# A change to a kernel

A Trainium2 kernel in raw Bass. Each change is traced through the code before it is run; then its result is given, and at the end why.

## The inputs

The reference program's inputs, by name, type and shape:

~~~text
L0_attn_x: float32 [4, 512, 128]
L0_attn_Wq: float32 [128, 128]
L0_attn_bq: float32 [128]
L0_attn_Wk: float32 [128, 128]
L0_attn_bk: float32 [128]
L0_attn_Wv: float32 [128, 128]
L0_attn_bv: float32 [128]
L0_ffn_W_enc: float32 [128, 256]
L0_ffn_b_enc: float32 [256]
L0_ffn_W_s2c: float32 [256, 64]
L0_ffn_b_s2c: float32 [64]
L0_ffn_Wr: float32 [64, 8]
L0_ffn_br: float32 [8]
L0_ffn_W1: float32 [8, 64, 128]
L0_ffn_b1: float32 [8, 128]
L0_ffn_W2: float32 [8, 128, 64]
L0_ffn_b2: float32 [8, 64]
L0_ffn_W_c2s: float32 [64, 256]
L0_ffn_b_c2s: float32 [256]
L0_ffn_W_dec: float32 [256, 128]
L0_ffn_b_dec: float32 [128]
L0_ffn_ln_g: float32 [128]
L0_ffn_ln_b: float32 [128]
~~~

## The kernel

This version passes the check below. Parts that the changes do not touch are left out, as marked.

~~~python
from contextlib import ExitStack
import concourse.bass as bass
from concourse import mybir
ALU = mybir.AluOpType
ACT = mybir.ActivationFunctionType
AX_X = mybir.AxisListType.X
F32 = mybir.dt.float32
F32R = mybir.dt.float32r
BF16 = mybir.dt.bfloat16
U32 = mybir.dt.uint32
P = 128
EPS = 1e-5
# ... lines 13 to 18 left out
):
    B, S, D = x.shape
    H = W_enc.shape[1]
    M = W_s2c.shape[1]
# ... lines 23 to 28 stand in the diff
    R_Q, R_K, R_ENC, R_C2S, R_B1 = 0, 1, 2, 2 + HC, 2 + 2 * HC
    R_S2C = R_B1 + E
    ROWS = R_S2C + 1
    x_dram = x.rearrange("b (p t) d -> b p t d", t=T)
    out_dram = out.rearrange("b (p t) d -> b p t d", t=T)
    with ExitStack() as ctx:
        def sb(name, shape, dt=F32):
            return ctx.enter_context(nc.sbuf_tensor(name, shape, dt))
        def psum(name):
            return ctx.enter_context(nc.psum_tensor(name, [P, 512], F32))
        def sem(name):
            return ctx.enter_context(nc.semaphore(name))
        ident = sb("ident", [P, P])
# ... lines 42 to 48 stand in the diff
        bv_all = sb("bv_all", [P, D])
        bias_rows = sb("bias_rows", [ROWS, P])
        bias_cols = sb("bias_cols", [P, ROWS])
        bias_half = sb("bias_half", [P, 2 * HC])
        bq_scaled = sb("bq_scaled", [P, 1])
        w_enc = sb("w_enc", [P, H])
        w_s2c_raw = sb("w_s2c_raw", [P, HC, M])
        w_s2c = sb("w_s2c", [P, HC, 2, M])
# ... lines 57 to 69 left out
        w_c2s_hi = sb("w_c2s_hi", [P, H], F32R)
        w_c2s_lo = sb("w_c2s_lo", [P, H], F32R)
        w_dec_raw = sb("w_dec_raw", [P, HC, D])
        w_dec = sb("w_dec", [P, HC, D])
# ... lines 74 to 81 left out
        x_in = sb("x_in", [P, B, T, D])
        x_mid = sb("x_mid", [P, B, T, D])
        x_out = sb("x_out", [P, B, T, D])
        xn = sb("xn", [P, 2, T, D])
# ... lines 86 to 90 left out
        prob_sum = sb("prob_sum", [P, 2, T])
        probs = sb("probs", [P, 2, T, S])
        probsT = sb("probsT", [P, 2, T, T, P])
        attn = sb("attn", [P, 2, T, D])
        hn = sb("hn", [P, 2, T, D])
        hT = sb("hT", [P, 2, S])
        spikes = sb("spikes", [P, 2, HC, S])
# ... lines 98 to 113 left out
        moe_parts = sb("moe_parts", [P, 2, S], F32R)
        spikes2 = sb("spikes2", [P, 2, HC, S])
        z1 = sb("z1", [P, 2, T, D])
        z = sb("z", [P, 2, T, D])
        zn = sb("zn", [P, 2, T, D])
        LN_X, LN_ATT, LN_MID, LN_DEC, LN_Z = range(5)
        stats = sb("stats", [P, 5, 2, T, 6])
        mean_var = sb("mean_var", [P, 5, 2, T, 2])
# ... lines 122 to 142 stand in the diff
        d_qkv = sem("d_qkv")
        d_rows = sem("d_rows")
# ... lines 145 to 153 left out
        d_out = sem("d_out")
        g_zero = sem("g_zero")
        g_const = sem("g_const")
# ... lines 157 to 169 stand in the diff
        pe_bcont = sem("pe_bcont")
        pe_bdec = sem("pe_bdec")
# ... lines 172 to 177 left out
        pe_o = sem("pe_o")
# ... lines 179 to 188 left out
        a_q = sem("a_q")
        a_k = sem("a_k")
        a_exp = sem("a_exp")
        a_pT = sem("a_pT")
        a_hT = sem("a_hT")
        a_enc = sem("a_enc")
        a_cont = sem("a_cont")
        a_e2 = sem("a_e2")
        a_h = sem("a_h")
        a_c2s = sem("a_c2s")
# ... lines 199 to 204 left out
        v_bdec = sem("v_bdec")
        v_stats = [sem(f"v_stats{n}") for n in range(5)]
        v_mv = [sem(f"v_mv{n}") for n in range(5)]
        v_xn = sem("v_xn")
# ... lines 209 to 214 stand in the diff
        v_logit = sem("v_logit")
        v_top = sem("v_top")
# ... lines 217 to 219 left out
        v_gated = sem("v_gated")
# ... lines 221 to 224 left out
        v_z1 = sem("v_z1")
        v_z = sem("v_z")
        v_zn = sem("v_zn")
        v_out = sem("v_out")
        block = ctx.enter_context(nc.Block())
        @block.sync
        def _(sp):
            def row(vec, n=1):
                return vec.rearrange("(a d) -> a d", a=n)
            sp.dma_start(x_in[:, 0], x_dram[0]).then_inc(d_x[0], 16)
            sp.dma_start(wq[:, :], Wq).then_inc(d_qkv, 16)
            sp.dma_start(bias_rows[R_Q:R_Q + 1, :], row(bq)).then_inc(d_rows, 16)
            sp.dma_start(bias_rows[R_K:R_K + 1, :], row(bk)).then_inc(d_rows, 16)
            sp.dma_start(wk[:, :], Wk).then_inc(d_qkv, 16)
            sp.dma_start(bias_rows[R_ENC:R_ENC + HC, :], row(b_enc, HC)).then_inc(d_rows, 16)
            sp.dma_start(bias_rows[R_C2S:R_C2S + HC, :], row(b_c2s, HC)).then_inc(d_rows, 16)
            sp.dma_start(bias_rows[R_B1:R_B1 + E, :], b1).then_inc(d_rows, 16)
            for half in range(2):
                sp.dma_start(bias_rows[R_S2C:R_S2C + 1, half * M:(half + 1) * M], row(b_s2c)).then_inc(d_rows, 16)
            sp.dma_start(wv[:, :], Wv).then_inc(d_qkv, 16)
            sp.dma_start(bv_all[:, :], bv.partition_broadcast(P)).then_inc(d_qkv, 16)
            sp.dma_start(x_in[:, 1], x_dram[1]).then_inc(d_x[1], 16)
            sp.dma_start(w_s2c_raw[:, :, :], W_s2c.rearrange("(c p) m -> p c m", p=P)).then_inc(d_s2c, 16)
            for half in range(2):
                sp.dma_start(w1_raw[half * M:(half + 1) * M], W1.rearrange("e m h -> m e h")).then_inc(d_w1, 16)
            sp.dma_start(w_enc[:, :], W_enc).then_inc(d_enc, 16)
            sp.dma_start(w_r[:, :], Wr).then_inc(d_router, 16)
            sp.dma_start(br_all[:, :], br.partition_broadcast(P)).then_inc(d_router, 16)
            sp.dma_start(b2_all[:, :], b2.rearrange("e m -> (e m)").partition_broadcast(P)).then_inc(d_b2, 16)
            sp.dma_start(w2[:, :, :], W2.rearrange("e h m -> h e m")).then_inc(d_w2, 16)
            sp.dma_start(w_dec_raw[:, :, :], W_dec.rearrange("(c p) d -> p c d", p=P)).then_inc(d_dec, 16)
            sp.dma_start(b_dec_row[:, :], row(b_dec)).then_inc(d_dec, 16)
            for half in range(2):
                sp.dma_start(w_c2s_raw[half * M:(half + 1) * M], W_c2s).then_inc(d_c2s, 16)
            sp.dma_start(x_in[:, 2], x_dram[2]).then_inc(d_x[2], 16)
            sp.dma_start(g_all[:, :], ln_g.partition_broadcast(P)).then_inc(d_ln, 16)
# ... lines 261 to 269 stand in the diff
            nc.gpsimd.memset(warm[:, :], 0.0).then_inc(g_warm, 1)
            nc.gpsimd.memset(minus_half[:, :], -0.5).then_inc(g_const, 1)
# ... lines 272 to 298 stand in the diff
            nc.gpsimd.memset(b_dec_stack[:, :], 0.0).then_inc(g_zero_rows, 1)
            nc.gpsimd.memset(b2_stack[:, :], 0.0).then_inc(g_zero_rows, 1)
            for e in range(E):
# ... lines 302 to 320 stand in the diff
                act.wait_ge(pe_xnT, b + 1)
                nc.scalar.activation(xnT[:, b % 2], ps_a[:, :], ACT.Identity).then_inc(a_xnT, 1)
            def q_out(b):
                act.wait_ge(pe_q, b + 1)
                nc.scalar.activation(qT[:, b % 2], ps_a[:, :], ACT.Identity, bias=bq_scaled[:, :],
                                     scale=SCALE).then_inc(a_q, 1)
            def k_out(b):
                act.wait_ge(pe_k, b + 1)
                nc.scalar.activation(kT[:, b % 2], ps_a[:, :], ACT.Identity,
                                     bias=bias_cols[:, R_K:R_K + 1]).then_inc(a_k, 1)
            def exps(b, t):
                act.wait_ge(v_max, T * b + t + 1)
                nc.scalar.activation(probs[:, b % 2, t], ps_s[t % 2][:, :], ACT.Exp, bias=neg_max[:, b % 2, t:t + 1],
                                     accum_out=prob_sum[:, b % 2, t:t + 1]).then_inc(a_exp, 1)
            def pT_out(b, t):
                act.wait_ge(pe_pT, T * b + t + 1)
                nc.scalar.activation(probsT[:, b % 2, t], ps_t[:, :].rearrange("p (k q) -> p k q", k=T),
                                     ACT.Identity).then_inc(a_pT, 1)
            def hT_out(b):
                act.wait_ge(pe_hT, b + 1)
# ... lines 341 to 347 stand in the diff
                if b == 0:
                    act.wait_ge(v_bcont, 1)
                nc.scalar.activation(cont[:, b % 2], slot(F_CONT)[:, :], ACT.Identity,
                                     bias=b_cont[:, :]).then_inc(a_cont, 1)
# ... lines 352 to 354 left out
            def relu(b, e):
                act.wait_ge(pe_h, E * b + e + 1)
                if e == 0 and b >= 1:
                    act.wait_ge(pe_y, T * b)
                nc.scalar.activation(hidden[:, e], slot(F_H + e)[:, :], ACT.Relu,
# ... lines 360 to 379 stand in the diff
            act.wait_ge(v_bias2, 3)
            q_out(0)
            xnT_out(1)
            exps(0, 0)
            pT_out(0, 0)
            q_out(1)
            exps(0, 1)
            pT_out(0, 1)
            exps(0, 2)
            k_out(1)
            pT_out(0, 2)
# ... lines 391 to 442 stand in the diff
                pe.wait_ge(v_xn, T * (b + 1))
                if b == 0:
                    pe.wait_ge(g_const, 2)
# ... lines 446 to 452 stand in the diff
            def project_q(b):
# ... lines 454 to 456 left out
                nc.tensor.matmul(ps_a[:, :], wq[:, :], xnT[:, b % 2], start=True, stop=True).then_inc(pe_q, 1)
            def project_k(b):
                if b >= 1:
                    pe.wait_ge(a_q, b + 1)
                nc.tensor.matmul((ps_a if b else ps_s[1])[:, :], wk[:, :], xnT[:, b % 2],
                                 start=True, stop=True).then_inc(pe_k, 1)
            def project_v(b):
                if b >= 1:
                    pe.wait_ge(a_k, b)
                for t in range(T):
                    mm = nc.tensor.matmul((ps_a if b else ps_t)[:, t * P:(t + 1) * P],
                                          xnT[:, b % 2, t * P:(t + 1) * P], wv[:, :], start=True, stop=True)
                mm.then_inc(pe_v, 1)
            def scores(b, t):
                if t == 0 and b == 0:
                    pe.wait_ge(a_q, 1)
                    pe.wait_ge(v_k0, 1)
                elif t == 0:
                    pe.wait_ge(a_k, b)
                if T * b + t >= 2:
                    pe.wait_ge(a_exp, T * b + t - 1)
                nc.tensor.matmul(ps_s[t % 2][:, :], qT[:, b % 2, t * P:(t + 1) * P], kT[:, b % 2],
                                 start=True, stop=True).then_inc(pe_s, 1)
            def turn_probs(b, t):
                pe.wait_ge(a_exp, T * b + t + 1)
                if T * b + t >= 1:
                    pe.wait_ge(a_pT, T * b + t)
                else:
                    pe.wait_ge(v_v, 1)
                for k in range(T):
                    mm = nc.tensor.transpose(ps_t[:, k * P:(k + 1) * P], probs[:, b % 2, t, k * P:(k + 1) * P],
                                             ident[:, :])
                mm.then_inc(pe_pT, 1)
            def attend(b, t):
# ... lines 491 to 507 stand in the diff
            def encode(b, c):
                pe.wait_ge(a_hT, b + 1)
# ... lines 510 to 524 stand in the diff
                mm.then_inc(pe_cont, 1)
            def route(b):
# ... lines 527 to 532 stand in the diff
                mm.then_inc(pe_logit, 1)
            def hidden_units(b, e):
                if e == 0:
# ... lines 536 to 543 stand in the diff
                    pe.wait_ge(a_h, E * b + e - 2)
                nc.tensor.matmul(slot(F_H + e)[:, :], w1_hi[:, e], cont_parts[:, b % 2], start=True, stop=False)
                nc.tensor.matmul(slot(F_H + e)[:, :], w1_lo[:, e], cont_parts[:, b % 2], start=False,
                                 stop=True).then_inc(pe_h, 1)
            def expert_out(b, t):
# ... lines 549 to 552 left out
                if t == T - 1:
                    pe.wait_ge(v_gated, T * b + 1)
                if t < T - 1:
                    pe.wait_ge(a_h, E * b + E - 2 + t)
                y = slot(F_Y + t)
                nc.tensor.matmul(y[:, :], ones_bf[:, :], b2_stack[:, :], start=True, stop=False)
                for e in range(E):
                    if t == 0:
                        pe.wait_ge(a_h, E * b + e + 1)
                    mm = nc.tensor.matmul(y[:, e * M:(e + 1) * M], hidden[:, e, t * P:(t + 1) * P], w2[:, e],
                                          start=False, stop=(e == E - 1))
                mm.then_inc(pe_y, 1)
            def turn_moe(b):
                pe.wait_ge(v_moe2, T * (b + 1))
                for t in range(T):
                    mm = nc.tensor.transpose(slot(F_MT)[:, t * P:(t + 1) * P],
                                             moe[:, b % 2, t].rearrange("p a m -> p (a m)"), ident[:, :])
# ... lines 570 to 580 stand in the diff
                if b == 0:
                    pe.wait_ge(v_bdec, 8)
                for t in range(T):
                    d = slot(F_DEC)[:, t * P:(t + 1) * P]
                    nc.tensor.matmul(d, ones_bf[:, :], b_dec_stack[:, :], start=True, stop=False)
                    for c in range(HC):
                        mm = nc.tensor.matmul(d, spikes2[:, b % 2, c, t * P:(t + 1) * P], w_dec[:, c],
                                              start=False, stop=(c == HC - 1))
                mm.then_inc(pe_dec, 1)
            turn_x(0)
            pe.wait_ge(d_rows, 16 * 7)
            nc.tensor.transpose(ps_o[:, 0:ROWS], bias_rows[:, :], ident[0:ROWS, 0:ROWS]).then_inc(pe_bias, 1)
            project_q(0)
            project_k(0)
            project_v(0)
            turn_x(1)
            scores(0, 0)
            scores(0, 1)
            project_q(1)
            turn_probs(0, 0)
            pe.wait_ge(g_s2c, 2)
            pe.wait_ge(g_const, 4)
            pe.wait_ge(v_bias, 1)
            for c in range(HC):
                mm = nc.tensor.matmul(ps_o[:, 0:1], w_s2c[:, c], ones[:, 0:1], start=(c == 0), stop=(c == HC - 1))
            mm.then_inc(pe_bcont, 1)
            scores(0, 2)
            pe.wait_ge(v_bcont, 1)
            attend(0, 0)
            turn_probs(0, 1)
            scores(0, 3)
            project_k(1)
            attend(0, 1)
            turn_probs(0, 2)
            project_v(1)
            attend(0, 2)
# ... lines 617 to 649 stand in the diff
                    scores(n, 3)
# ... lines 651 to 664 stand in the diff
                expert_out(b, 1)
                if more2:
                    turn_x(m)
                expert_out(b, 2)
                if more2:
                    project_q(m)
# ... lines 671 to 710 stand in the diff
                                        bv_all[:, :].unsqueeze(1).to_broadcast([P, T, D]), ALU.add).then_inc(v_v, 1)
            def row_max(b, t):
# ... lines 713 to 730 stand in the diff
                dve.wait_ge(v_hi, b + 1)
                nc.vector.tensor_tensor(cont_parts[M:P, b % 2], cont[M:P, b % 2],
                                        cont_parts[M:P, b % 2].bitcast(F32), ALU.subtract).then_inc(v_cont, 1)
            def router_top(b):
                i = b % 2
                dve.wait_ge(pe_logit, b + 1)
                nc.vector.tensor_tensor(logits[:, i], slot(F_LOGIT)[:, 0:T * E].rearrange("p (t e) -> p t e", t=T),
                                        br_all[:, :].unsqueeze(1).to_broadcast([P, T, E]), ALU.add).then_inc(v_logit, 1)
                dve.wait_ge(v_logit, b + 1)
                for t in range(T):
                    nc.vector.max(top[:, i, t], logits[:, i, t]).then_inc(v_top, 1)
                for t in range(T):
                    dve.wait_ge(v_top, T * b + t + 1)
                    nc.vector.max_index(top_no[:, i, t], top[:, i, t], logits[:, i, t]).then_inc(v_topno, 1)
                nc.vector.tensor_tensor(top_diff[:, i], top[:, i, :, 1], top[:, i, :, 0], ALU.subtract).then_inc(v_diff, 1)
            def router_gates(b):
# ... lines 747 to 765 left out
                nc.vector.tensor_tensor(gate[:, i], pick1[:, i], pick2[:, i], ALU.add).then_inc(v_gate, 2)
# ... lines 767 to 769 left out
            def combine(b, t):
# ... lines 771 to 775 left out
                nc.vector.tensor_tensor(gated[:, n % 2], slot(F_Y + t)[:, :].rearrange("p (e m) -> p e m", e=E),
                                        gate[:, b % 2, t].unsqueeze(2).to_broadcast([P, E, M]),
                                        ALU.mult).then_inc(v_gated, 1)
                if t >= 1:
                    double(b, t - 1)
                dve.wait_ge(v_gated, n + 1)
                nc.vector.tensor_reduce(moe[:, b % 2, t, 0], gated[:, n % 2].rearrange("p e m -> p m e"), AX_X,
                                        ALU.add).then_inc(v_moe, 1)
                if t == T - 1:
                    double(b, t)
            def split_moe(b):
                dve.wait_ge(pe_moeT, b + 1)
                nc.vector.tensor_copy(moe_parts[:, b % 2], slot(F_MT)[:, :]).then_inc(v_mhi, 1)
                dve.wait_ge(v_mhi, b + 1)
                nc.vector.tensor_tensor(moe_parts[M:P, b % 2], slot(F_MT)[M:P, :],
# ... lines 791 to 818 stand in the diff
            nc.vector.tensor_copy(bias_cols[:, :], ps_o[:, 0:ROWS]).then_inc(v_bias, 1)
            dve.wait_ge(v_bias, 1)
            nc.vector.tensor_scalar(bq_scaled[:, :], bias_cols[:, R_Q:R_Q + 1], SCALE, None, ALU.mult).then_inc(v_bias2, 1)
            nc.vector.tensor_scalar(bias_half[:, 0:HC], bias_cols[:, R_ENC:R_ENC + HC], 0.5, None,
                                    ALU.mult).then_inc(v_bias2, 1)
            nc.vector.tensor_scalar(bias_half[:, HC:2 * HC], bias_cols[:, R_C2S:R_C2S + HC], 0.5, None,
                                    ALU.mult).then_inc(v_bias2, 1)
# ... lines 826 to 828 left out
            nc.vector.tensor_scalar(kT[:, 0], ps_s[1][:, :], bias_cols[:, R_K:R_K + 1], None, ALU.add).then_inc(v_k0, 1)
            add_bv(0)
            row_max(0, 0)
            row_max(0, 1)
            dve.wait_ge(pe_bcont, 1)
            nc.vector.tensor_tensor(b_cont[:, :], ps_o[:, 0:1], bias_cols[:, R_S2C:R_S2C + 1], ALU.add).then_inc(
                v_bcont, 1)
            row_max(0, 2)
            dve.wait_ge(d_w1, 32)
            nc.vector.tensor_copy(w1_hi[:, :, :], w1_raw[:, :, :]).then_inc(v_w1, 1)
            row_max(0, 3)
            dve.wait_ge(v_w1, 1)
# ... lines 841 to 848 stand in the diff
                nc.vector.tensor_tensor(rest, row, hi, ALU.subtract).then_inc(s, 1)
                dve.wait_ge(s, base + 2)
                nc.vector.tensor_copy(mid, rest).then_inc(s, 1)
                dve.wait_ge(s, base + 3)
# ... lines 853 to 860 stand in the diff
            dve.wait_ge(g_zero_rows, 2)
# ... lines 862 to 867 stand in the diff
                if b == 1:
# ... lines 869 to 884 stand in the diff
                    nc.vector.tensor_copy(w_c2s_hi[:, :], w_c2s_raw[:, :]).then_inc(v_c2s, 1)
# ... lines 886 to 916 stand in the diff
        "L0_ffn_ln_g", "L0_ffn_ln_b"]
# ... lines 918 to 933 left out
~~~

## The check

Each version is built for the chip and then run in the instruction-level simulator with its race detector on. The run must end, and the outputs must be finite and agree with the reference within bounds. A version can fail by a data race, a semaphore race, a deadlock, NaN or inf, wrong values, a read of memory that it has not written, or a refusal by the build. The simulator fills memory that was never written with NaN and refuses most reads of bytes that still belong to an earlier tile. The race detector takes semaphore waits and drains, with what follows from them, as order. Queue order serves between TensorE's matmuls and transposes, except in the row-tile case below; on another engine it does not order a compute instruction's write after an earlier compute instruction's read, whatever the distance. It also counts as data races, when nothing orders them, two engines on one PSUM bank and 32-partition quadrant, reads included; two matmuls from different row tiles of one tiling mode into one bank and quadrant; and two Pool instructions in which different Q7 cores both read or both write the same 16 partitions, the cores being counted from each operand's start partition. A wait on an engine's compute instruction covers its earlier compute instructions. Most reads of SBUF or PSUM bytes last written under another tensor's name are refused, padding included.

## Change 1, to the kernel above

~~~diff
--- before.py
+++ after.py
@@ -23,6 +23,7 @@
     E = Wr.shape[1]
     EH = W1.shape[2]
     T = S // P
+    TH = T // 2
     HC = H // P
     assert D == P and EH == P and M == 64 and E == 8 and T * D == 512 and E * M == 512
     SCALE = float(D) ** -0.5
@@ -42,7 +43,7 @@
         ones = sb("ones", [P, P])
         ones_bf = sb("ones_bf", [P, P], BF16)
         expert_no = sb("expert_no", [P, E])
-        minus_half = sb("minus_half", [P, T])
+        minus_half = sb("minus_half", [P, TH])
         wq = sb("wq", [P, D])
         wk = sb("wk", [P, D])
         wv = sb("wv", [P, D])
@@ -122,21 +123,15 @@
         eps_term = sb("eps_term", [P, 2, T])
         var_eps = sb("var_eps", [P, 5, 2, T])
         rstd = sb("rstd", [P, 5, 2, T])
-        neg_mean = sb("neg_mean", [P, 5, 2, T])
-        shift = sb("shift", [P, 5, 2, T])
         warm = sb("warm", [P, 1])
         ps_s = [psum("ps_s0"), psum("ps_s1")]
         ps_t = psum("ps_t")
         ps_a = psum("ps_a")
         ps_o = psum("ps_o")
         ring = [psum("ps_f0"), psum("ps_f1"), psum("ps_f2")]
-        F_ENC, F_CONT, F_LOGIT, F_H = 0, HC, 1 + HC, 2 + HC
+        F_HT, F_ENC, F_MT, F_C2S, F_CONT, F_DEC, F_LOGIT, F_H = 0, (1, 3), 2, (4, 5), 6, 7, 8, 9
         F_Y = F_H + E
-        F_MT = F_Y + T
-        F_HT = F_MT + 1
-        F_C2S = F_HT + 1
-        F_DEC = F_C2S + HC
-        assert (F_DEC + 1) % 3 == 0
+        assert (F_Y + T) % 3 == 0
         def slot(product):
             return ring[product % 3]
         d_x = [sem(f"d_x{b}") for b in range(B)]
@@ -157,13 +152,9 @@
         g_s2c = sem("g_s2c")
         g_dec = sem("g_dec")
         g_zero_rows = sem("g_zero_rows")
-        g_eps = [sem(f"g_eps{n}") for n in range(5)]
-        g_shift = [sem(f"g_shift{n}") for n in range(5)]
         g_warm = sem("g_warm")
-        v_negm = [sem(f"v_negm{n}") for n in range(5)]
+        v_veps = [sem(f"v_veps{n}") for n in range(5)]
         v_k0 = sem("v_k0")
-        a_attn = sem("a_attn")
-        a_hn = sem("a_hn")
         a_warm = sem("a_warm")
         g_rstd = [sem(f"g_rstd{n}") for n in range(5)]
         pe_bias = sem("pe_bias")
@@ -209,6 +200,8 @@
         v_v = sem("v_v")
         v_max = sem("v_max")
         v_epst = sem("v_epst")
+        v_attn = sem("v_attn")
+        v_hn = sem("v_hn")
         v_mid = sem("v_mid")
         v_hi = sem("v_hi")
         v_cont = sem("v_cont")
@@ -261,9 +254,11 @@
             sp.dma_start(b_all[:, :], ln_b.partition_broadcast(P)).then_inc(d_ln, 16)
             sp.dma_start(x_in[:, 3], x_dram[3]).then_inc(d_x[3], 16)
             for b in range(B):
-                sp.wait_ge(v_out, b + 1)
-                sp.dma_start(out_dram[b], x_out[:, b]).then_inc(d_out, 16)
-            sp.wait_ge(d_out, 16 * B)
+                for h in range(2):
+                    part = slice(TH * h, TH * (h + 1))
+                    sp.wait_ge(v_out, 2 * b + h + 1)
+                    sp.dma_start(out_dram[b, :, part], x_out[:, b, part]).then_inc(d_out, 16)
+            sp.wait_ge(d_out, 16 * 2 * B)
         @block.gpsimd
         def _(pool):
             nc.gpsimd.memset(ident[:, :], 0.0).then_inc(g_zero, 1)
@@ -272,27 +267,16 @@
             pool.wait_ge(g_zero, 1)
             nc.gpsimd.affine_select(out=ident[:, :], in_=ident[:, :], compare_op=ALU.not_equal, fill=1.0, base=0,
                                     pattern=[[-1, P]], channel_multiplier=1).then_inc(g_const, 1)
-            def inverse_std(n, b):
-                i = b % 2
-                pool.wait_ge(v_mv[n], T * (b + 1))
-                variance = mean_var[:, n, i, :, 1]
-                if n == LN_ATT:
-                    pool.wait_ge(v_epst, b + 1)
-                    nc.gpsimd.tensor_tensor(var_eps[:, n, i], variance, eps_term[:, i], ALU.add).then_inc(g_eps[n], 1)
-                else:
-                    nc.gpsimd.tensor_scalar(var_eps[:, n, i], variance, EPS, None, ALU.add).then_inc(g_eps[n], 1)
-                pool.wait_ge(g_eps[n], b + 1)
-                nc.gpsimd.tensor_tensor(rstd[:, n, i], var_eps[:, n, i], minus_half[:, :], ALU.pow).then_inc(
-                    g_rstd[n], 1)
-                if n in (LN_ATT, LN_MID):
-                    pool.wait_ge(g_rstd[n], b + 1)
-                    pool.wait_ge(v_negm[n], b + 1)
-                    nc.gpsimd.tensor_tensor(shift[:, n, i], neg_mean[:, n, i], rstd[:, n, i], ALU.mult).then_inc(
-                        g_shift[n], 1)
-            inverse_std(LN_X, 0)
+            def inverse_std(n, b, h):
+                part = (slice(None), n, b % 2, slice(TH * h, TH * (h + 1)))
+                pool.wait_ge(v_veps[n], 2 * b + h + 1)
+                nc.gpsimd.tensor_tensor(rstd[part], var_eps[part], minus_half[:, :], ALU.pow).then_inc(g_rstd[n], 1)
+            for h in range(2):
+                inverse_std(LN_X, 0, h)
             nc.gpsimd.memset(ones[:, :], 1.0).then_inc(g_const, 1)
             nc.gpsimd.memset(ones_bf[:, :], 1.0).then_inc(g_const, 1)
-            inverse_std(LN_X, 1)
+            for h in range(2):
+                inverse_std(LN_X, 1, h)
             pool.wait_ge(d_s2c, 16)
             for half in range(2):
                 nc.gpsimd.tensor_scalar(w_s2c[:, :, half], w_s2c_raw[:, :, :], 0.5, None, ALU.mult).then_inc(g_s2c, 1)
@@ -302,19 +286,18 @@
                 nc.gpsimd.memset(expert_no[:, e:e + 1], float(e)).then_inc(g_const, 1)
             pool.wait_ge(d_dec, 32)
             nc.gpsimd.tensor_scalar(w_dec[:, :, :], w_dec_raw[:, :, :], 0.5, None, ALU.mult).then_inc(g_dec, 1)
-            inverse_std(LN_ATT, 0)
-            inverse_std(LN_MID, 0)
-            for b in range(B):
-                if b >= 1:
-                    inverse_std(LN_DEC, b - 1)
-                    inverse_std(LN_Z, b - 1)
-                if b + 2 < B:
-                    inverse_std(LN_X, b + 2)
-                if b + 1 < B:
-                    inverse_std(LN_ATT, b + 1)
-                    inverse_std(LN_MID, b + 1)
-            inverse_std(LN_DEC, B - 1)
-            inverse_std(LN_Z, B - 1)
+            for b in range(B + 1):
+                for h in range(2 if b >= 1 else 0):
+                    inverse_std(LN_DEC, b - 1, h)
+                for h in range(2 if b >= 1 else 0):
+                    inverse_std(LN_Z, b - 1, h)
+                for h in range(2 if 2 <= b + 1 < B else 0):
+                    inverse_std(LN_X, b + 1, h)
+                if b < B:
+                    inverse_std(LN_ATT, b, 0)
+                    inverse_std(LN_MID, b, 0)
+                    inverse_std(LN_ATT, b, 1)
+                    inverse_std(LN_MID, b, 1)
         @block.scalar
         def _(act):
             def xnT_out(b):
@@ -341,7 +324,7 @@
                 nc.scalar.activation(hT[:, b % 2], slot(F_HT)[:, :], ACT.Identity).then_inc(a_hT, 1)
             def encode(b, c):
                 act.wait_ge(pe_enc, HC * b + c + 1)
-                nc.scalar.activation(spikes[:, b % 2, c], slot(F_ENC + c)[:, :], ACT.Tanh,
+                nc.scalar.activation(spikes[:, b % 2, c], slot(F_ENC[c])[:, :], ACT.Tanh,
                                      bias=bias_half[:, c:c + 1], scale=0.5).then_inc(a_enc, 1)
             def cont_out(b):
                 act.wait_ge(pe_cont, b + 1)
@@ -360,20 +343,8 @@
                                      bias=bias_cols[:, R_B1 + e:R_B1 + e + 1]).then_inc(a_h, 1)
             def spike(b, c):
                 act.wait_ge(pe_c2s, HC * b + c + 1)
-                nc.scalar.activation(spikes2[:, b % 2, c], slot(F_C2S + c)[:, :], ACT.Tanh,
+                nc.scalar.activation(spikes2[:, b % 2, c], slot(F_C2S[c])[:, :], ACT.Tanh,
                                      bias=bias_half[:, HC + c:HC + c + 1], scale=0.5).then_inc(a_c2s, 1)
-            def attn_norm(b):
-                act.wait_ge(g_shift[LN_ATT], b + 1)
-                for t in range(T):
-                    nc.scalar.activation(attn[:, b % 2, t], ps_o[:, t * P:(t + 1) * P], ACT.Identity,
-                                         bias=shift[:, LN_ATT, b % 2, t:t + 1],
-                                         scale=rstd[:, LN_ATT, b % 2, t:t + 1]).then_inc(a_attn, 1)
-            def mid_norm(b):
-                act.wait_ge(g_shift[LN_MID], b + 1)
-                for t in range(T):
-                    nc.scalar.activation(hn[:, b % 2, t], x_mid[:, b, t], ACT.Identity,
-                                         bias=shift[:, LN_MID, b % 2, t:t + 1],
-                                         scale=rstd[:, LN_MID, b % 2, t:t + 1]).then_inc(a_hn, 1)
             act.wait_ge(g_warm, 1)
             nc.scalar.activation(warm[:, :], warm[:, :], ACT.Exp).then_inc(a_warm, 1)
             xnT_out(0)
@@ -391,52 +362,51 @@
             exps(0, 3)
             pT_out(0, 3)
             exps(1, 0)
-            attn_norm(0)
-            mid_norm(0)
+            exps(1, 1)
             hT_out(0)
+            for c in range(HC):
+                encode(0, c)
+            cont_out(0)
             for b in range(B):
                 n, m = b + 1, b + 2
                 more, more2 = n < B, m < B
-                encode(b, 0)
-                encode(b, 1)
-                if more:
-                    exps(n, 1)
-                cont_out(b)
+                relu(b, 0)
                 if more:
                     pT_out(n, 0)
-                relu(b, 0)
+                relu(b, 1)
                 if more:
                     exps(n, 2)
-                relu(b, 1)
                 relu(b, 2)
+                if more:
+                    pT_out(n, 1)
                 second_exp(b)
-                if more:
-                    pT_out(n, 1)
                 relu(b, 3)
                 if more:
                     exps(n, 3)
                 relu(b, 4)
+                if more:
+                    pT_out(n, 2)
                 relu(b, 5)
-                if more:
-                    pT_out(n, 2)
                 relu(b, 6)
+                if more:
+                    pT_out(n, 3)
                 relu(b, 7)
-                if more:
-                    pT_out(n, 3)
                 if more2:
                     xnT_out(m)
-                if more:
-                    attn_norm(n)
-                if more2:
                     q_out(m)
                     k_out(m)
                 if more:
-                    mid_norm(n)
                     hT_out(n)
+                    for c in range(HC):
+                        encode(n, c)
+                if more2:
+                    exps(m, 0)
                 for c in range(HC):
                     spike(b, c)
-                if more2:
-                    exps(m, 0)
+                if more:
+                    cont_out(n)
+                if more2:
+                    exps(m, 1)
         @block.tensor
         def _(pe):
             def turn_x(b):
@@ -446,7 +416,7 @@
                 elif b == 1:
                     pe.wait_ge(a_q, 1)
                 else:
-                    pe.wait_ge(v_v, b)
+                    pe.wait_ge(v_attn, T * (b - 1) + TH)
                 for t in range(T):
                     mm = nc.tensor.transpose(ps_a[:, t * P:(t + 1) * P], xn[:, b % 2, t], ident[:, :])
                 mm.then_inc(pe_xnT, 1)
@@ -491,17 +461,19 @@
                 pe.wait_ge(a_pT, T * b + t + 1)
                 if t == 0:
                     pe.wait_ge(v_v, b + 1)
-                    if b >= 1:
-                        pe.wait_ge(a_attn, T * b)
+                if t == 0 and b == 0:
+                    pe.wait_ge(a_q, 2)
+                if t == TH and b >= 1:
+                    pe.wait_ge(v_attn, T * b)
                 for k in range(T):
-                    mm = nc.tensor.matmul(ps_o[:, t * P:(t + 1) * P], probsT[:, b % 2, t, k], v[:, b % 2, k],
+                    mm = nc.tensor.matmul((ps_o if t >= TH or b == 0 else ps_a)[:, t * P:(t + 1) * P], probsT[:, b % 2, t, k], v[:, b % 2, k],
                                           start=(k == 0), stop=(k == T - 1))
-                if t == T - 1:
+                if t % TH == TH - 1:
                     mm.then_inc(pe_o, 1)
             def turn_h(b):
-                pe.wait_ge(a_hn, T * (b + 1))
+                pe.wait_ge(v_hn, T * (b + 1))
                 if b >= 1:
-                    pe.wait_ge(v_gated, T * b)
+                    pe.wait_ge(v_gated, T * b - 2)
                 for t in range(T):
                     mm = nc.tensor.transpose(slot(F_HT)[:, t * P:(t + 1) * P], hn[:, b % 2, t], ident[:, :])
                 mm.then_inc(pe_hT, 1)
@@ -510,15 +482,13 @@
                 if b == 0:
                     pe.wait_ge(d_enc, 16)
                 else:
-                    pe.wait_ge(a_c2s, HC * b - 1 + c)
-                nc.tensor.matmul(slot(F_ENC + c)[:, :], w_enc[:, c * P:(c + 1) * P], hT[:, b % 2],
+                    pe.wait_ge(v_gated, T * b - 1)
+                nc.tensor.matmul(slot(F_ENC[c])[:, :], w_enc[:, c * P:(c + 1) * P], hT[:, b % 2],
                                  start=True, stop=True).then_inc(pe_enc, 1)
             def to_cont(b):
                 pe.wait_ge(a_enc, HC * (b + 1))
                 if b == 0:
                     pe.wait_ge(g_s2c, 2)
-                else:
-                    pe.wait_ge(v_z1, T * b)
                 for c in range(HC):
                     mm = nc.tensor.matmul(slot(F_CONT)[:, :], w_s2c[:, c], spikes[:, b % 2, c],
                                           start=(c == 0), stop=(c == HC - 1))
@@ -527,6 +497,8 @@
                 pe.wait_ge(a_cont, b + 1)
                 if b == 0:
                     pe.wait_ge(d_router, 32)
+                else:
+                    pe.wait_ge(a_c2s, HC * b)
                 for t in range(T):
                     mm = nc.tensor.matmul(slot(F_LOGIT)[:, t * E:(t + 1) * E], cont[0:M, b % 2, t * P:(t + 1) * P],
                                           w_r[:, :], start=True, stop=True)
@@ -536,8 +508,8 @@
                     pe.wait_ge(v_cont, b + 1)
                     if b == 0:
                         pe.wait_ge(v_w1, 2)
-                if e == 1:
-                    pe.wait_ge(a_cont, b + 1)
+                if e == 1 and b >= 1:
+                    pe.wait_ge(v_z1, T * b)
                 if e == 2:
                     pe.wait_ge(v_logit, b + 1)
                 if e >= 3:
@@ -570,11 +542,13 @@
                 mm.then_inc(pe_moeT, 1)
             def to_spikes(b, c):
                 pe.wait_ge(v_mparts, b + 1)
+                if b + 1 < B:
+                    pe.wait_ge(a_enc, HC * (b + 1) + 1)
                 if b == 0:
                     pe.wait_ge(v_c2s, 2)
-                nc.tensor.matmul(slot(F_C2S + c)[:, :], w_c2s_hi[:, c * P:(c + 1) * P], moe_parts[:, b % 2],
+                nc.tensor.matmul(slot(F_C2S[c])[:, :], w_c2s_hi[:, c * P:(c + 1) * P], moe_parts[:, b % 2],
                                  start=True, stop=False)
-                nc.tensor.matmul(slot(F_C2S + c)[:, :], w_c2s_lo[:, c * P:(c + 1) * P], moe_parts[:, b % 2],
+                nc.tensor.matmul(slot(F_C2S[c])[:, :], w_c2s_lo[:, c * P:(c + 1) * P], moe_parts[:, b % 2],
                                  start=False, stop=True).then_inc(pe_c2s, 1)
             def decode(b):
                 pe.wait_ge(a_c2s, HC * (b + 1))
@@ -617,33 +591,30 @@
             turn_probs(0, 3)
             attend(0, 3)
             scores(1, 0)
+            scores(1, 1)
             pe.wait_ge(g_dec, 1)
             pe.wait_ge(a_pT, T)
             for c in range(HC):
                 nc.tensor.matmul(ps_t[:, 0:D], ones[:, :], w_dec[:, c], start=(c == 0), stop=False)
             nc.tensor.matmul(ps_t[:, 0:D], ones[0:1, :], b_dec_row[:, :], start=False, stop=True).then_inc(pe_bdec, 1)
             turn_h(0)
+            for c in range(HC):
+                encode(0, c)
+            to_cont(0)
+            route(0)
+            pe.wait_ge(v_bdec, 2)
             for b in range(B):
                 n, m = b + 1, b + 2
                 more, more2 = n < B, m < B
-                encode(b, 0)
-                encode(b, 1)
-                if more:
-                    scores(n, 1)
-                to_cont(b)
-                if b == 0:
-                    pe.wait_ge(v_bdec, 2)
+                hidden_units(b, 0)
                 if more:
                     turn_probs(n, 0)
-                route(b)
+                hidden_units(b, 1)
                 if more:
                     scores(n, 2)
-                hidden_units(b, 0)
-                hidden_units(b, 1)
+                hidden_units(b, 2)
                 if more:
                     attend(n, 0)
-                hidden_units(b, 2)
-                if more:
                     turn_probs(n, 1)
                 hidden_units(b, 3)
                 if more:
@@ -651,14 +622,13 @@
                 hidden_units(b, 4)
                 if more:
                     attend(n, 1)
+                    turn_probs(n, 2)
                 hidden_units(b, 5)
-                if more:
-                    turn_probs(n, 2)
                 hidden_units(b, 6)
-                hidden_units(b, 7)
                 if more:
                     attend(n, 2)
                     turn_probs(n, 3)
+                hidden_units(b, 7)
                 expert_out(b, 0)
                 if more:
                     attend(n, 3)
@@ -671,40 +641,59 @@
                 expert_out(b, 3)
                 if more2:
                     project_k(m)
+                if more:
+                    turn_h(n)
+                if more2:
+                    project_v(m)
+                if more:
+                    encode(n, 0)
                 turn_moe(b)
-                if more2:
-                    project_v(m)
-                if more:
-                    turn_h(n)
+                if more:
+                    encode(n, 1)
+                if more2:
+                    scores(m, 0)
                 for c in range(HC):
                     to_spikes(b, c)
-                if more2:
-                    scores(m, 0)
+                if more:
+                    to_cont(n)
                 decode(b)
+                if more:
+                    route(n)
+                if more2:
+                    scores(m, 1)
         @block.vector
         def _(dve):
-            def statistics(n, b, source):
-                for t in range(T):
+            def statistics(n, b, h, source):
+                tiles = range(TH * h, TH * (h + 1))
+                part = slice(TH * h, TH * (h + 1))
+                for t in tiles:
                     nc.vector.bn_stats(stats[:, n, b % 2, t], source(t)).then_inc(v_stats[n], 1)
-                for t in range(T):
+                for t in tiles:
                     dve.wait_ge(v_stats[n], T * b + t + 1)
                     nc.vector.bn_aggr(mean_var[:, n, b % 2, t], stats[:, n, b % 2, t]).then_inc(v_mv[n], 1)
-                if n in (LN_ATT, LN_MID):
-                    dve.wait_ge(v_mv[n], T * (b + 1))
-                    nc.vector.tensor_scalar(neg_mean[:, n, b % 2], mean_var[:, n, b % 2, :, 0], -1.0, None,
-                                            ALU.mult).then_inc(v_negm[n], 1)
+                dve.wait_ge(v_mv[n], T * b + TH * (h + 1))
+                if n == LN_ATT:
+                    nc.vector.tensor_tensor(var_eps[:, n, b % 2, part], mean_var[:, n, b % 2, part, 1],
+                                            eps_term[:, b % 2, part], ALU.add).then_inc(v_veps[n], 1)
+                else:
+                    nc.vector.tensor_scalar(var_eps[:, n, b % 2, part], mean_var[:, n, b % 2, part, 1], EPS, None,
+                                            ALU.add).then_inc(v_veps[n], 1)
+            def normed(n, b, h, source, result, done):
+                dve.wait_ge(g_rstd[n], 2 * b + h + 1)
+                for t in range(TH * h, TH * (h + 1)):
+                    nc.vector.tensor_scalar(result(t), source(t), mean(n, b, t), inv(n, b, t), ALU.subtract,
+                                            ALU.mult).then_inc(done, 1)
             def mean(n, b, t):
                 return mean_var[:, n, b % 2, t, 0:1]
             def inv(n, b, t):
                 return rstd[:, n, b % 2, t:t + 1]
             def x_stats(b):
                 dve.wait_ge(d_x[b], 16)
-                statistics(LN_X, b, lambda t: x_in[:, b, t])
+                for h in range(2):
+                    statistics(LN_X, b, h, lambda t: x_in[:, b, t])
             def x_norm(b):
-                dve.wait_ge(g_rstd[LN_X], b + 1)
-                for t in range(T):
-                    nc.vector.tensor_scalar(xn[:, b % 2, t], x_in[:, b, t], mean(LN_X, b, t), inv(LN_X, b, t),
-                                            ALU.subtract, ALU.mult).then_inc(v_xn, 1)
+                for h in range(2):
+                    normed(LN_X, b, h, lambda t: x_in[:, b, t], lambda t: xn[:, b % 2, t], v_xn)
             def add_bv(b):
                 dve.wait_ge(pe_v, b + 1)
                 nc.vector.tensor_tensor(v[:, b % 2], (ps_a if b else ps_t)[:, :].rearrange("p (t d) -> p t d", t=T),
@@ -713,18 +702,26 @@
                 dve.wait_ge(pe_s, T * b + t + 1)
                 nc.vector.tensor_reduce(neg_max[:, b % 2, t:t + 1], ps_s[t % 2][:, :], AX_X, ALU.max,
                                         negate=True).then_inc(v_max, 1)
-            def attn_stats(b):
-                dve.wait_ge(a_exp, T * (b + 1))
-                nc.vector.scalar_tensor_tensor(eps_term[:, b % 2], prob_sum[:, b % 2], EPS, prob_sum[:, b % 2],
-                                               ALU.mult, ALU.mult).then_inc(v_epst, 1)
-                dve.wait_ge(pe_o, b + 1)
-                statistics(LN_ATT, b, lambda t: ps_o[:, t * P:(t + 1) * P])
-            def add_attn(b):
-                dve.wait_ge(a_attn, T * (b + 1))
-                nc.vector.tensor_tensor(x_mid[:, b], attn[:, b % 2], x_in[:, b], ALU.add).then_inc(v_mid, 1)
-            def mid_stats(b):
-                dve.wait_ge(v_mid, b + 1)
-                statistics(LN_MID, b, lambda t: x_mid[:, b, t])
+            def attn_out(b, t):
+                return (ps_o if t >= TH or b == 0 else ps_a)[:, t * P:(t + 1) * P]
+            def attn_stats(b, h):
+                dve.wait_ge(a_exp, T * b + TH * (h + 1))
+                part = slice(TH * h, TH * (h + 1))
+                nc.vector.scalar_tensor_tensor(eps_term[:, b % 2, part], prob_sum[:, b % 2, part], EPS,
+                                               prob_sum[:, b % 2, part], ALU.mult, ALU.mult).then_inc(v_epst, 1)
+                dve.wait_ge(v_epst, 2 * b + h + 1)
+                dve.wait_ge(pe_o, 2 if b == 0 else 2 * b + h + 1)
+                statistics(LN_ATT, b, h, lambda t: attn_out(b, t))
+            def mid_stats(b, h):
+                normed(LN_ATT, b, h, lambda t: attn_out(b, t), lambda t: attn[:, b % 2, t], v_attn)
+                dve.wait_ge(v_attn, T * b + TH * (h + 1))
+                part = slice(TH * h, TH * (h + 1))
+                nc.vector.tensor_tensor(x_mid[:, b, part], attn[:, b % 2, part], x_in[:, b, part],
+                                        ALU.add).then_inc(v_mid, 1)
+                dve.wait_ge(v_mid, 2 * b + h + 1)
+                statistics(LN_MID, b, h, lambda t: x_mid[:, b, t])
+            def mid_norm(b, h):
+                normed(LN_MID, b, h, lambda t: x_mid[:, b, t], lambda t: hn[:, b % 2, t], v_hn)
             def split_cont(b):
                 dve.wait_ge(a_cont, b + 1)
                 nc.vector.tensor_copy(cont_parts[:, b % 2], cont[:, b % 2]).then_inc(v_hi, 1)
@@ -791,28 +788,26 @@
                                         moe_parts[M:P, b % 2].bitcast(F32), ALU.subtract).then_inc(v_mparts, 1)
             def dec_stats(b):
                 dve.wait_ge(pe_dec, b + 1)
-                statistics(LN_DEC, b, lambda t: slot(F_DEC)[:, t * P:(t + 1) * P])
-                dve.wait_ge(v_mv[LN_DEC], T * (b + 1))
+                for h in range(2):
+                    statistics(LN_DEC, b, h, lambda t: slot(F_DEC)[:, t * P:(t + 1) * P])
                 for t in range(T):
                     nc.vector.scalar_tensor_tensor(z1[:, b % 2, t], slot(F_DEC)[:, t * P:(t + 1) * P],
                                                    mean(LN_DEC, b, t), g_all[:, :], ALU.subtract,
                                                    ALU.mult).then_inc(v_z1, 1)
-            def dec_norm(b):
-                dve.wait_ge(g_rstd[LN_DEC], b + 1)
-                for t in range(T):
+            def z_stats(b, h):
+                dve.wait_ge(g_rstd[LN_DEC], 2 * b + h + 1)
+                for t in range(TH * h, TH * (h + 1)):
                     dve.wait_ge(v_z1, T * b + t + 1)
                     nc.vector.scalar_tensor_tensor(z[:, b % 2, t], z1[:, b % 2, t], inv(LN_DEC, b, t), b_all[:, :],
                                                    ALU.mult, ALU.add).then_inc(v_z, 1)
-            def z_stats(b):
-                dve.wait_ge(v_z, T * (b + 1))
-                statistics(LN_Z, b, lambda t: z[:, b % 2, t])
-            def z_norm(b):
-                dve.wait_ge(g_rstd[LN_Z], b + 1)
-                for t in range(T):
-                    nc.vector.tensor_scalar(zn[:, b % 2, t], z[:, b % 2, t], mean(LN_Z, b, t), inv(LN_Z, b, t),
-                                            ALU.subtract, ALU.mult).then_inc(v_zn, 1)
-                dve.wait_ge(v_zn, T * (b + 1))
-                nc.vector.tensor_tensor(x_out[:, b], zn[:, b % 2], x_mid[:, b], ALU.add).then_inc(v_out, 1)
+                dve.wait_ge(v_z, T * b + TH * (h + 1))
+                statistics(LN_Z, b, h, lambda t: z[:, b % 2, t])
+            def z_norm(b, h):
+                normed(LN_Z, b, h, lambda t: z[:, b % 2, t], lambda t: zn[:, b % 2, t], v_zn)
+                dve.wait_ge(v_zn, T * b + TH * (h + 1))
+                part = slice(TH * h, TH * (h + 1))
+                nc.vector.tensor_tensor(x_out[:, b, part], zn[:, b % 2, part], x_mid[:, b, part],
+                                        ALU.add).then_inc(v_out, 1)
             x_stats(0)
             x_norm(0)
             dve.wait_ge(pe_bias, 1)
@@ -841,8 +836,14 @@
             nc.vector.tensor_tensor(w1_lo[:, :, :], w1_raw[:, :, :], w1_hi[:, :, :].bitcast(F32),
                                     ALU.subtract).then_inc(v_w1, 1)
             add_bv(1)
-            attn_stats(0)
+            attn_stats(0, 0)
+            attn_stats(0, 1)
             row_max(1, 0)
+            mid_stats(0, 0)
+            mid_stats(0, 1)
+            row_max(1, 1)
+            mid_norm(0, 0)
+            mid_norm(0, 1)
             def split_row(row, rest, hi, mid, stack, s, base):
                 nc.vector.tensor_copy(hi, row).then_inc(s, 1)
                 dve.wait_ge(s, base + 1)
@@ -853,8 +854,6 @@
                 nc.vector.tensor_copy(stack[0:1], hi[0:1]).then_inc(s, 1)
                 nc.vector.tensor_copy(stack[32:33], mid[32:33]).then_inc(s, 1)
                 nc.vector.tensor_tensor(stack[64:65], rest[64:65], mid[64:65], ALU.subtract).then_inc(s, 1)
-            add_attn(0)
-            mid_stats(0)
             dve.wait_ge(pe_bdec, 1)
             nc.vector.tensor_copy(b_dec_sum[:, :], ps_t[:, 0:D]).then_inc(v_bdec, 2)
             dve.wait_ge(d_b2, 16)
@@ -862,6 +861,7 @@
             split_row(b2_all[:, :], b2_rest[:, :], b2_hi[:, :], b2_mid[:, :], b2_stack[:, :], v_b2, 0)
             dve.wait_ge(v_bdec, 2)
             split_row(b_dec_sum[:, :], b_dec_rest[:, :], b_dec_hi[:, :], b_dec_mid[:, :], b_dec_stack[:, :], v_bdec, 2)
+            split_cont(0)
             for b in range(B):
                 n, m = b + 1, b + 2
                 more, more2 = n < B, m < B
@@ -869,16 +869,9 @@
                     dve.wait_ge(d_ln, 32)
                 if b >= 1:
                     dec_stats(b - 1)
-                if more:
+                router_top(b)
+                if b >= 1 and more:
                     row_max(n, 1)
-                if b >= 1:
-                    dec_norm(b - 1)
-                split_cont(b)
-                if more:
-                    row_max(n, 2)
-                router_top(b)
-                if b >= 1:
-                    z_stats(b - 1)
                 if b == 0:
                     dve.wait_ge(d_c2s, 32)
                     dve.wait_ge(g_const, 12)
@@ -886,31 +879,46 @@
                     dve.wait_ge(v_c2s, 1)
                     nc.vector.tensor_tensor(w_c2s_lo[:, :], w_c2s_raw[:, :], w_c2s_hi[:, :].bitcast(F32),
                                             ALU.subtract).then_inc(v_c2s, 1)
+                for h in range(2 if b >= 1 else 0):
+                    z_stats(b - 1, h)
                 router_gates(b)
                 if more:
+                    row_max(n, 2)
+                for h in range(2 if b >= 1 else 0):
+                    z_norm(b - 1, h)
+                if more:
                     row_max(n, 3)
-                if b >= 1:
-                    z_norm(b - 1)
                 if more2:
                     x_stats(m)
+                if more:
+                    attn_stats(n, 0)
+                if more2:
                     x_norm(m)
+                if more:
+                    mid_stats(n, 0)
                 combine(b, 0)
                 if more:
-                    attn_stats(n)
+                    attn_stats(n, 1)
+                    mid_norm(n, 0)
                 combine(b, 1)
                 if more:
-                    add_attn(n)
-                    mid_stats(n)
+                    mid_stats(n, 1)
                 combine(b, 2)
+                if more:
+                    mid_norm(n, 1)
                 combine(b, 3)
+                if more2:
+                    add_bv(m)
                 split_moe(b)
                 if more2:
-                    add_bv(m)
                     row_max(m, 0)
+                if more:
+                    split_cont(n)
             dec_stats(B - 1)
-            dec_norm(B - 1)
-            z_stats(B - 1)
-            z_norm(B - 1)
+            for h in range(2):
+                z_stats(B - 1, h)
+            for h in range(2):
+                z_norm(B - 1, h)
 _INS = ["L0_attn_x", "L0_attn_Wq", "L0_attn_bq", "L0_attn_Wk", "L0_attn_bk", "L0_attn_Wv", "L0_attn_bv",
         "L0_ffn_W_enc", "L0_ffn_b_enc", "L0_ffn_W_s2c", "L0_ffn_b_s2c", "L0_ffn_Wr", "L0_ffn_br", "L0_ffn_W1",
         "L0_ffn_b1", "L0_ffn_W2", "L0_ffn_b2", "L0_ffn_W_c2s", "L0_ffn_b_c2s", "L0_ffn_W_dec", "L0_ffn_b_dec",
~~~

### Trace

1. The diff, in order.
- Constants: `TH = T // 2` (2); `minus_half` becomes [P, TH]; `neg_mean` and `shift` go.
- PSUM ring: products are renumbered. HT is 0, ENC (1, 3), MT 2, C2S (4, 5), CONT 6, DEC 7, LOGIT 8, H 9 to 16, Y 17 to 20.
- Semaphores: `g_eps`, `g_shift`, `v_negm`, `a_attn`, `a_hn` go; `v_veps`, `v_attn`, `v_hn` come.
- SP: output goes out in halves, on `v_out` 2b+h+1.
- Pool: `inverse_std(n, b, h)` is one `pow` per half, and the main loop is re-indexed over `range(B + 1)`.
- ACT: `attn_norm` and `mid_norm` leave; encode, cont_out and exps move earlier.
- PE: the order is changed, `attend` uses `ps_a` for t < 2 when b >= 1, and the ring waits are new.
- DVE: statistics and norms run per half, and the two norms arrive from ACT.

2. Ring banks (product mod 3). PE order from `turn_h(n)` on: HT bank 0, ENC0 bank 1, MT bank 2, ENC1 bank 0, C2S0 bank 1, C2S1 bank 2, CONT bank 0, DEC bank 1, LOGIT bank 2, H0 bank 0, H1 bank 1, H2 bank 2, and Y at 2, 0, 1, 2. Is each bank freed before reuse? HT follows Y1: `v_gated, T * b - 2` is 2 for b=1, which covers combine(0,1). ENC0 follows Y2: 3 covers combine(0,2). ENC1 follows HT: `a_hT, b + 1`. C2S0 follows ENC0: `a_enc, HC * (b + 1) + 1` is 3 for b=0. C2S1 follows MT: `v_mparts`. CONT follows ENC1: `a_enc`. DEC follows C2S0: `a_c2s, HC * (b + 1)`. LOGIT follows C2S1: `a_c2s, HC * b`. H0 follows CONT through `v_cont`, H1 follows DEC through `v_z1, T * b`, and H2 follows LOGIT through `v_logit`. The ring closes. For b=0, H1 follows ENC0, which `to_cont(0)` already awaited.

3. `ps_a` and `ps_o`. Could `attend(1, 0)` overwrite V in `ps_a`? `pe.wait_ge(v_v, b + 1)` is 2, so add_bv(1) has read it. `turn_x(2)` waits `v_attn` >= 4*1+2 = 6, which is the first half of item 1 normed. `attend(1, 2)` writes `ps_o` after `v_attn` >= 4, all of item 0. The DVE reads `ps_o` for item 0 only after `pe_o` >= 2, so PE is not writing the bank. For b=1 half 0 it reads `ps_a` at `pe_o` >= 3 while PE may write `ps_o`, another bank. No collision.

4. `ps_s` and `ps_t` at startup. `scores(1, 1)` waits `a_exp` >= 4, so both readers of item 0's t=3 are done. `exps(1, 1)` waits `v_max` >= 6; row_max(1,0) and row_max(1,1) are the fifth and sixth. `turn_probs(1, 0)` reuses `ps_t` after b_dec; `pe.wait_ge(v_bdec, 2)` now stands before the loop and closes that.

5. Operands of the new instructions. `pow` on Pool takes SBUF slices of shape [P, 2] against `minus_half[:, :]` of [P, 2]. `normed` with a PSUM source has one PSUM tensor input and per-partition scalars in SBUF, and the Trainium skill's PSUM page permits one tensor input from PSUM on VectorE. `var_eps` is written by the DVE after `dve.wait_ge(v_mv[n], ...)`, and for LN_ATT after `v_epst`. These are legal and initialised.

6. Pool and DVE at startup. Pool: X(0,0), X(0,1), X(1,0), X(1,1), which brings `g_rstd[LN_X]` to 4. Loop trip b=0: the DEC and Z ranges are 0, and the X condition `2 <= b + 1 < B` is 2 <= 1, false. Then ATT(0,0), MID(0,0), ATT(0,1), MID(0,1). The DVE does attn_stats(0,0) and (0,1), then mid_stats(0,0), which waits `g_rstd[LN_ATT]` >= 1 and raises `v_veps[LN_MID]` to 1. This frees Pool's MID(0,0), then ATT(0,1), which lets mid_stats(0,1) run. No cycle there.

7. Pool trip b=1. Its order is DEC(0,0), DEC(0,1), Z(0,0), Z(0,1), then X(2,0), X(2,1) (2 <= 2 < 4), ATT(1,0), MID(1,0), ATT(1,1), MID(1,1). B is 4, since SP loads `x_in[:, 3]` from `x_dram[3]` and `x_in` has B entries. The first instruction waits `pool.wait_ge(v_veps[n], 2 * b + h + 1)`, that is `v_veps[LN_DEC]` >= 1. Its only producer is `statistics(LN_DEC, 0, 0, ...)` inside `dec_stats(0)`.

8. When does the DVE reach `dec_stats(0)`? The loop has `if b >= 1: dec_stats(b - 1)`, so in trip b=1. What must trip b=0 pass first? It runs router_top(0), the w_c2s split, router_gates(0), row_max(1,2), row_max(1,3), then, with m=2 < 4, `x_stats(m)`, `attn_stats(n, 0)` and `x_norm(m)`. `x_norm(2)` calls normed(LN_X, 2, 0), whose wait is `dve.wait_ge(g_rstd[n], 2 * b + h + 1)` = 5.

9. Can `g_rstd[LN_X]` reach 5 another way? It stands at 4 after startup. The fifth increment is X(2,0), which sits behind DEC(0,0) on Pool's in-order stream. Pool's block is wholly printed around the loop, and no other instruction increments this semaphore. So Pool waits at DEC(0,0) for `dec_stats(0)`, while the DVE waits at `x_norm(2)` for X(2,0). This is a closed cycle.

10. Was the old order free of it? The removed Pool loop at b=0 ran `inverse_std(LN_X, b + 2)`, X(2), then ATT(1) and MID(1), and only at b=1 DEC(0). The new loop writes `inverse_std(LN_X, b + 1, h)` and `inverse_std(LN_ATT, b, 0)` after DEC(b-1), which puts each of these one item late relative to the DVE's loop. The DVE's trip b still does item b+2's X and item b+1's attention before item b's decode. Even without X, mid_stats(1,0) would need ATT(1,0), also behind DEC(0).

11. Does PE or ACT open the cycle? PE can finish `hidden_units(0, 7)` and start `expert_out(0, 0)`, but Y3 needs `v_gated` >= 1 from `combine(0, 0)`, which the DVE has after x_norm(2). `decode(0)` is therefore not reached either, and `v_veps[LN_DEC]` cannot rise in any case while the DVE is stopped.

12. Remaining places before the stop. `x_stats(2)` reuses `stats`, `mean_var` and `var_eps` of parity 0. Later DVE self-waits cover the reads of item 0, and the wait on `g_rstd[LN_X]` in x_norm covers Pool's read. `prob_sum` halves: attn_stats(1,0) waits `a_exp` >= 6 and reads columns 0 and 1 only. No race appears before the stop. SP's `v_out` waits are never met but only follow the hang.

13. Weighing. Ring banks, `ps_a` sharing and half-wise counts close. The Pool loop order against the DVE's `x_norm(2)` makes a cycle that no timing can open, and nothing found is met earlier. The forecast is a deadlock in trip b=0 of the DVE loop.

Verdict before the run: it deadlocks (chance of passing: 3 in 100).

### Result

The version failed with a data race.

~~~text
RaceCondition: Single-core race (core 0)
READ(minus_half) without proper synchronization with prior op WRITE(minus_half) which is Pool instruction #7, but this READ is only synchronized with Pool instructions through #5.
Prior Instruction I-102 :  PL Memset out=[dt.float32@minus_half_set:[[2, 128], [1, 2]]] mode=Const constant=3204448256  update:S[g_const]++1
Current Instruction I-108 :  PL TensorTensor wait:S[v_veps0]>=1 out=[dt.float32@rstd_set:[[40, 128], [1, 2]]] in=[dt.float32@var_eps_set:[[40, 128], [1, 2]], dt.float32@minus_half_set:[[2, 128], [1, 2]]] op=AluOpType.pow  update:S[g_rstd0]++1
~~~

## Trying a fix

The message has Pool's `pow`, I-108, reading `minus_half` while Pool instruction #7, the memset I-102, may still be writing it; its known order reaches only #5. The removed `inverse_std` waited on `g_eps`, which came from a later Pool instruction and so covered the memset. Its replacement waits only on `v_veps`, a DVE semaphore, and Pool's `g_zero` wait precedes nothing later than the ident memset. A repair must supply a Pool completion: `g_const` reaches 1 at the memset and 2 at `affine_select`. Waiting for 2 once, before the first `pow`, covers every use and counts every increment issued so far. Separately, steps 7 to 10 found Pool's DEC(0) before X(2), while DVE needs X(2) before `dec_stats(0)`. Decode and Z can move one Pool trip later.

~~~diff
--- before.py
+++ after.py
@@ -272,4 +272,5 @@
                 pool.wait_ge(v_veps[n], 2 * b + h + 1)
                 nc.gpsimd.tensor_tensor(rstd[part], var_eps[part], minus_half[:, :], ALU.pow).then_inc(g_rstd[n], 1)
+            pool.wait_ge(g_const, 2)
             for h in range(2):
                 inverse_std(LN_X, 0, h)
@@ -287,9 +288,9 @@
             pool.wait_ge(d_dec, 32)
             nc.gpsimd.tensor_scalar(w_dec[:, :, :], w_dec_raw[:, :, :], 0.5, None, ALU.mult).then_inc(g_dec, 1)
-            for b in range(B + 1):
-                for h in range(2 if b >= 1 else 0):
-                    inverse_std(LN_DEC, b - 1, h)
-                for h in range(2 if b >= 1 else 0):
-                    inverse_std(LN_Z, b - 1, h)
+            for b in range(B + 2):
+                for h in range(2 if b >= 2 else 0):
+                    inverse_std(LN_DEC, b - 2, h)
+                for h in range(2 if b >= 2 else 0):
+                    inverse_std(LN_Z, b - 2, h)
                 for h in range(2 if 2 <= b + 1 < B else 0):
                     inverse_std(LN_X, b + 1, h)
~~~

The `g_const` wait orders the memset before all `pow` reads, and both counted increments need nothing from another engine. Pool then runs ATT(0), X(2), ATT(1), DEC(0), Z(0), X(3), ATT(2), with MID beside each ATT, as DVE asks for them. `range(B + 2)` still reaches DEC(3) and Z(3), so every count is kept. The main risk is another race in the reordered PSUM or SBUF reuse, some of whose waits are left out. A pass is more likely than not. Chance of passing: 77 in 100.

The patched version deadlocked.

~~~text
DeadlockException: Deadlock detected!
simulate(): machine quiescent with 50 timeline(s) still parked — deadlock:
  core 0 I-1381: parked on SemWait { wait: SyncWait { sync_type: semaphore, id: 161, ant_name: Some("a_e2"), wait_mode: sem_ge_imm, wait_value: Some(1), wait_reg: None }, receive_overhead_ns: 7 }
  core 0 I-1383: parked on DeviceAcquire { device: Engine { engine: DVE, component: WAIT_STAGE }, role: OTHER, parts: DeviceParts { mask: 65535, mode: 0 } }
  core 0 I-1385: parked on DeviceAcquire { device: Engine { engine: DVE, component: WAIT_STAGE }, role: OTHER, parts: DeviceParts { mask: 65535, mode: 0 } }
  core 0 I-1386: parked on DeviceAcquire { device: Engine { engine: DVE, component: WAIT_STAGE }, role: OTHER, parts: DeviceParts { mask: 65535, mode: 0 } }
[cut]
~~~

### A second try, on top of the first

The reported race is gone and another fault that it hid now shows, one that the first patch and the trace did not treat. The printed part has DVE's I-1381 waiting for `a_e2` >= 1, with later DVE instructions queued behind it; the rest is cut. The left-out body of `router_gates(0)` likely holds that wait, and `second_exp(0)` is its likely producer. ACT reaches `second_exp(0)` only after `exps(1, 2)`, which waits `v_max` >= 4+2+1 = 7. Startup gives six: four for item 0, two for item 1. The seventh is `row_max(1, 2)`, which the change placed behind `router_gates(b)`; formerly it stood before `router_top(b)`. A repair can issue that maximum before the gates. Moving it on DVE keeps ACT's new order and every count. `row_max(n, 3)` may stay: `exps(n, 3)` follows `second_exp(b)`.

~~~diff
--- before.py
+++ after.py
@@ -883,7 +883,7 @@
                 for h in range(2 if b >= 1 else 0):
                     z_stats(b - 1, h)
+                if more:
+                    row_max(n, 2)
                 router_gates(b)
-                if more:
-                    row_max(n, 2)
                 for h in range(2 if b >= 1 else 0):
                     z_norm(b - 1, h)
~~~

`scores(1, 2)` needs `a_exp` >= 5 and follows `hidden_units(0, 1)` on PE, neither of which needs the gates. So `v_max` reaches 7, `exps(1, 2)` runs, and `pT_out(1, 1)` and then `second_exp(0)` follow. In later trips `dec_stats` and `router_top` still come first, so H1 and H2 are served. No count changes. The remaining risk is a race or cycle further on, beyond the point either run reached. Chance of passing: 77 in 100.

The patched version passed the check.

The pass confirms the combined repair in the simulator; it was not run on a chip. It cures both the race and the later cycle and takes back only orderings. The Pool reordering was never run alone. That `router_gates` waits on `a_e2` rests on left-out lines, which the message supports. In the first cause, "`g_zero` wait precedes nothing later" should read that the wait covers nothing later than the `ident` memset. Moving `second_exp(b)` ahead of `exps(n, 2)` on ACT is another place to mend, though it was not run.

## Why change 1 failed

The rule comes from the check: Pool queue order does not count, so a wait must cover the memset before the first `pow` reads its output. `v_veps[n]` cannot serve: the DVE's chain up to its first increment waits on `d_x` and its own semaphores, on nothing from Pool. In the original, `pool.wait_ge(g_eps[n], b + 1)` stood before the `pow` and protected more than `var_eps`.

The second fault follows another rule: on engines that wait in order, a producer may not stand behind a wait which needs, through a second engine, what it produces. The change broke that rule on DVE with the third row maximum and the gates.

Whether a chip is harmed by the missing memset wait is unclear. Both operands start at partition 0, so each Q7 core reads only what it wrote itself. The Trainium skill's GPSIMD page describes the stale read for partitions that a different core wrote.

The trace in hindsight. Step 5 went wrong. It checked `minus_half[:, :]` for shape and engine, then wrote "These are legal and initialised", without asking which wait orders the memset before the `pow`. Step 1 recorded that `g_eps` goes, but no step asked what its wait had protected besides `var_eps`. Steps 12 and 13 repeat the error: "No race appears before the stop", and nothing met earlier than the deadlock.

The cycle of steps 7 to 9 follows from the printed code, but no run showed it: the race stopped the first, and the next already had Pool's loop reordered. The patched version does not have it, since X of item b + 2 and the attention norms of item b + 1 come before the decode norm of item b.

Step 8 also let the DVE pass `router_gates(0)` without asking what it waits for. The run after the first try stopped there on `a_e2`, before `x_norm(2)`. So step 13's claim that nothing is met earlier fails here too, and so does step 9's that the DVE waits at `x_norm(2)`. Step 11's claim that PE can finish `hidden_units(0, 7)` fails as well: `attend(1, 1)`, ahead of it on PE, waits for `a_pT` >= 6, and its producer `pT_out(1, 1)` stands on ACT behind the blocked `exps(1, 2)`. The patched version issues `row_max(n, 2)` first.

To carry over. When a change moves a step to another engine and deletes the same-engine wait that followed it, list every earlier write on that engine that the wait also covered, constants from a memset included, and find the wait that now orders each one before its first read. When it also reorders an engine's steps, follow each wait, through the other engines, to its producer, and check that the producer does not stand behind that wait.
